# A change to a kernel

A Trainium2 kernel in raw Bass. Each change is traced through the code before it is run; then its result is given, and at the end why.

## The inputs

From the reference program:

~~~python
kernel_name = 'mk_gnn_preln_d1_gnn_r8_358d78'
_drawn_inputs = setup_inputs
def setup_inputs(seed: int=0):
    np.random.seed(seed)
    _w = jnp.asarray
    def _rec_inputs():
        import jax
        import jax.numpy as jnp
        _gk = jax.random.key(seed)
        x = -4.129e-05 + 1 * jax.random.normal(jax.random.fold_in(_gk, 1), (6250, 128), jnp.float32)
        src = jax.random.randint(jax.random.fold_in(_gk, 2), (200000,), 0, 6250, jnp.int32)
        dst = jax.random.randint(jax.random.fold_in(_gk, 3), (200000,), 0, 6250, jnp.int32)
        _o = jnp.argsort(dst, stable=True)
        src = src[_o]
        dst = dst[_o]
        edge_type_16 = jax.random.randint(jax.random.fold_in(_gk, 12), (200000,), 0, 16, jnp.int32)
        return (x, src, dst, edge_type_16)
    x, src, dst, edge_type_16 = _rec_inputs()
    def _L0_gnn_setup():
        import jax, jax.numpy as jnp
        import numpy as np
        N_NODES = 6250
        N_REL = 16
        EMB = 128
        N_BASES = 16
        N_EDGES = 125000
        key = jax.random.key(seed)
        ks = jax.random.split(key, 9)
        src = jax.random.randint(ks[0], (N_EDGES,), 0, N_NODES)
        rel = jax.random.randint(ks[1], (N_EDGES,), 0, N_REL)
        dst = jax.random.randint(ks[2], (N_EDGES,), 0, N_NODES)
        embeddings = jax.random.normal(ks[3], (N_NODES, EMB), dtype=jnp.float32)
        tokeys = jax.random.normal(ks[4], (EMB, EMB), dtype=jnp.float32) / np.sqrt(EMB)
        toqueries = jax.random.normal(ks[5], (EMB, EMB), dtype=jnp.float32) / np.sqrt(EMB)
        relations = jax.random.normal(ks[6], (N_REL, EMB), dtype=jnp.float32)
        comps = jax.random.normal(ks[7], (N_REL, N_BASES), dtype=jnp.float32) / np.sqrt(N_BASES)
        bases_w = jax.random.normal(ks[8], (N_BASES, EMB, EMB), dtype=jnp.float32) / np.sqrt(EMB)
        return {'src': src, 'rel': rel, 'dst': dst, 'embeddings': embeddings, 'tokeys': tokeys, 'toqueries': toqueries, 'relations': relations, 'comps': comps, 'bases_w': bases_w}
    _L0_gnn_all = _L0_gnn_setup()
    _L0_gnn_in = {k: v for k, v in _L0_gnn_all.items() if k in ('tokeys', 'toqueries', 'relations', 'comps', 'bases_w')}
    del _L0_gnn_all
    return {'x': x, 'src': src, 'dst': dst, 'edge_type_16': edge_type_16, 'L0_gnn_tokeys': _L0_gnn_in['tokeys'], 'L0_gnn_toqueries': _L0_gnn_in['toqueries'], 'L0_gnn_relations': _L0_gnn_in['relations'], 'L0_gnn_comps': _L0_gnn_in['comps'], 'L0_gnn_bases_w': _L0_gnn_in['bases_w']}
def setup_inputs(seed=0):
    import zlib
    import numpy as np
    out = dict(_drawn_inputs(seed))
    spreads = {}
    factors = {}
    for name, (base, spread) in spreads.items():
        noise = np.random.default_rng([zlib.crc32(name.encode()), seed]).standard_normal(out[name].shape)
        drawn = base * np.exp(spread * noise) if base else spread * noise
        out[name] = jnp.asarray(drawn.astype(out[name].dtype))
    for name, factor in factors.items():
        out[name] = (out[name] * factor).astype(out[name].dtype)
    return out
~~~

## The kernel

This version passes the check below. Parts that the changes do not touch are left out, as marked.

~~~python
from contextlib import ExitStack
import concourse.bass as bass
from concourse import mybir
from concourse.alu_op_type import AluOpType as ALU
ACT = mybir.ActivationFunctionType
AX = mybir.AxisListType
F32 = mybir.dt.float32
F16 = mybir.dt.float16
BF16 = mybir.dt.bfloat16
I32 = mybir.dt.int32
P = 128
EMB = 128
EPS = 1e-5
def program(nc, x, src, dst, rel, tokeys, toqueries, relations, comps, bases_w, out):
    N = x.shape[0]
    E = src.shape[0]
    R = relations.shape[0]
    NBASE = comps.shape[1]
    assert R == 16 and NBASE == 16 and x.shape[1] == EMB
    NB = -(-N // P)
    LASTN = N - (NB - 1) * P
    EP = 125
    NCOL = E // EP
# ... lines 24 to 43 stand in the diff
        def sem(name):
            return ctx.enter_context(nc.semaphore(name))
        bank = [ctx.enter_context(nc.psum_tensor(f"bank{i}", [P, 512], F32)) for i in range(8)]
        arena = sb("arena", [P, 3 * G * EMB], F32)
        Q = P // NBASE
        bases = arena[:, 0:EMB * EMB // Q].rearrange("p (h j) -> p h j", j=EMB)
        Gbuf = [arena[:, p * G * EMB:(p + 1) * G * EMB].rearrange("p (k i) -> p k i", k=G) for p in range(2)]
        OW = arena[:, 2 * G * EMB:3 * G * EMB].rearrange("p (k n) -> p k n", k=G)
        marks = arena[0:NB, 2 * G * EMB:3 * G * EMB]
        stage = sb("stage", [P, 8192], F32)
# ... lines 54 to 60 stand in the diff
        gen_nloc = stage[0:EP, 0:NCOL]
        gen_rel = stage[0:EP, NCOL:2 * NCOL]
        gen_cnt = stage[:, 4 * NCOL:4 * NCOL + NB * R]
        gen_cnt_half = [gen_cnt[:, k * HALF:(k + 1) * HALF] for k in range(2)]
        gen_w = stage[:, 4 * NCOL + NB * R:4 * NCOL + 2 * NB * R]
# ... lines 66 to 71 left out
        X = sb("X", [P, NB, EMB], F32)
# ... lines 73 to 78 left out
        q2 = sb("q2", [EP, NCOL, 2], F16)
# ... lines 80 to 82 left out
        iotaS = sb("iotaS", [EP, WIN], F16)
        iotaN = sb("iotaN", [P, P], BF16)
        identf = sb("identf", [P, P], F32)
        ident4k = sb("ident4k", [P, P], F16)
        ident16 = sb("ident16", [P, P], F16)
        identb = sb("identb", [P, P], BF16)
# ... lines 89 to 98 stand in the diff
        PAY = [pay_all[0:EP, p, :].rearrange("p (t x b) -> p t x b", t=TC, x=2) for p in range(2)]
        late = pay_all[:, :, :].rearrange("p a b -> p (a b)")
# ... lines 101 to 112 stand in the diff
        relT = sb("relT", [P, R], F32)
        compsT = sb("compsT", [NBASE, R], F32)
        spread = sb("spread", [NBASE, NBASE, P // NBASE], F32)
        QI = sb("QI", [P, 2], I32)
# ... lines 117 to 121 left out
        HT = [sb(f"HT{p}", [P, P], F32) for p in range(2)]
        SO = sb("SO", [P, 2 * P], F32)
        PR = [sb(f"PR{p}", [P, P], F32) for p in range(2)]
        V = sb("V", [P, NB, R], F32)
# ... lines 126 to 132 stand in the diff
        RI = sb("RI", [P, G], I32)
        IDX = [sb(f"IDX{p}", [P, G], I32) for p in range(2)]
        NLI = sb("NLI", [P, 2, G], I32)
        NLF = sb("NLF", [P, G], BF16)
        INV = sb("INV", [P, G], F32)
        RRF = sb("RRF", [P, G], BF16)
# ... lines 139 to 150 left out
        gen_bucket, gen_bw = small[:, 0:NB], small[:, 64:64 + NB]
        gen_r, gen_we = small[:, 128:128 + R], small[:, 160:161]
        gen_node = PR[0][0:EP, :]
        gen_nodeT = HT[0][:, 0:EP]
# ... lines 155 to 162 stand in the diff
            g_sum_mm g_added g_out g_stored""".split()
        s = {n: sem("s_" + n) for n in names}
        zst = [s["zst0"], s["zst1"]]
        rl = [s["rl0"], s["rl1"]]
# ... lines 167 to 170 left out
        def over_t(ap, n):
            return ap.unsqueeze(2).broadcast_to([ap.shape[0], ap.shape[1], n])
        def over_b(ap, n):
            return ap.unsqueeze(1).broadcast_to([ap.shape[0], n, *ap.shape[1:]])
        def pairs(ap):
# ... lines 176 to 185 stand in the diff
        TPB = (5, 6, 7)
        LKB = ((0, 1), (6, 7))
        def run_steps(eng, step, last):
            for i in range(4):
                step(i, i % 2)
            with eng.Fori(2, (NB - 1) // 2) as j:
                step(j * 2, 0)
                step(j * 2 + 1, 1)
            for i in range(NB - 1, last + 1):
                step(i, i % 2)
        def dyn(i):
            return not isinstance(i, int)
        block = ctx.enter_context(nc.Block())
        @block.sync
        def _(sp):
            ev = lambda a: a.rearrange("(p c) -> p c", p=EP)
            for k, a in enumerate((src, dst, rel)):
                sp.dma_start(raw[k][0:EK, :], ev(a)[0:EK, :]).then_inc(s["edges_in"], 16)
                sp.dma_start(raw[k][EK:EP, :], ev(a)[EK:EP, :]).then_inc(s["edges_in"], 16)
            for k in range(4):
                sp.dma_start(X[:, XB[k]:XB[k + 1], :], x[XB[k] * P:XB[k + 1] * P, :].rearrange("(b p) i -> p b i", p=P))\
                    .then_inc(x_in[k], 16)
                if k == 0:
                    sp.dma_start(bases.rearrange("p h j -> p (h j)"), bases_w.rearrange("b (q h) j -> (b q) (h j)", q=Q))\
                        .then_inc(s["bases_in"], 16)
            sp.wait_ge(s["const"], 1)
            LK = LASTN // 16 * 16
            sp.dma_start(X[0:LK, NB - 1, :], x[(NB - 1) * P:(NB - 1) * P + LK, :]).then_inc(x_in[4], 16)
# ... lines 214 to 220 stand in the diff
                sp.dma_start(zr, ZS[par][0:n, :]).then_inc(zst[par], 16)
            LOW = (HOLE - 1) // P // 2
            with sp.Fori(0, LOW) as j:
                store_z(j * 2, 0, 0)
                store_z(j * 2 + 1, 1, 0)
            with sp.Fori(LOW, (NB - 1) // 2) as j:
                store_z(j * 2, 0, 2)
                store_z(j * 2 + 1, 1, 2)
            store_z(NB - 1, 0, 2, LASTN)
            sp.wait_ge(s["scat"], NCH * 16)
# ... lines 231 to 246 stand in the diff
                    bucket(j * 2 + 2, 0)
                    bucket(j * 2 + 3, 1)
                bucket(NB - 1, 0)
                store_out(NB - 2, 1)
                store_out(NB - 1, 0, LASTN)
                sp.wait_ge(ost[0], 16 * ((NB + 1) // 2))
                sp.wait_ge(ost[1], 16 * (NB // 2))
            with sp.If(bad > 0):
                sp.wait_ge(zst[0], 16 * ((NB + 1) // 2))
                sp.wait_ge(zst[1], 16 * (NB // 2))
                for k, a in enumerate((src, dst, rel)):
                    sp.dma_start(raw[k], ev(a)).then_inc(s["g_edges"], 16)
                sp.wait_ge(s["g_out"], 1)
                sp.dma_start(out[0:(NB - 1) * P, :].rearrange("(b p) i -> p b i", p=P), X[:, 0:NB - 1, :])\
                    .then_inc(s["g_stored"], 16)
                sp.dma_start(out[(NB - 1) * P:N, :], X[0:LASTN, NB - 1, :]).then_inc(s["g_stored"], 16)
                sp.wait_ge(s["g_stored"], 32)
        @block.gpsimd
        def _(pool):
# ... lines 266 to 268 left out
            g.drain().then_inc(s["const"], 1)
            g.iota(iotaB[:], [[1, NBP]], base=0, channel_multiplier=0, allow_small_or_imprecise_dtypes=True)
            g.iota(iotaS[:], [[1, WIN]], base=0, channel_multiplier=0, allow_small_or_imprecise_dtypes=True)
            g.iota(iotaN[:], [[1, P]], base=0, channel_multiplier=0, allow_small_or_imprecise_dtypes=True)
            g.memset(identf[:], 0.0)
            g.memset(ident4k[:], 0.0)
            g.memset(ident16[:], 0.0)
            g.memset(identb[:], 0.0)
# ... lines 277 to 282 stand in the diff
            g.memset(epsc[:], EPS)
            g.iota(POSI[:], [[0, 1]], base=0, channel_multiplier=STRIDE)
            g.drain().then_inc(s["const"], 1)
            pool.wait_ge(s["const"], 2)
            g.tensor_copy(POS[:, 0:1], POSI[:])
            for t, fill in ((identf, 1.0), (ident4k, 4096.0), (ident16, 1.0), (identb, 1.0)):
                g.affine_select(out=t[:], in_=t[:], compare_op=ALU.not_equal, fill=fill, base=0,
                                pattern=[[-1, P]], channel_multiplier=1)
            g.affine_select(out=spread[:], in_=spread[:], compare_op=ALU.not_equal, fill=1.0, base=0,
                            pattern=[[1, NBASE], [0, Q]], channel_multiplier=-1)
            g.affine_select(out=before16[:], in_=before16[:], compare_op=ALU.is_gt, fill=0.0, base=0,
# ... lines 294 to 302 stand in the diff
                g.memset(Gbuf[p], 0.0).then_inc(s["marks_sb"], 1)
            def chunk_counts(i, par):
                pool.wait_ge(s["ncount"], i + 1)
                if dyn(i) or i >= 1:
                    pool.wait_ge(s["pos"], i)
                g.tensor_tensor(POS[:, bass.ds(i + 1, 1)], POS[:, bass.ds(i, 1)], COUNT[:, bass.ds(i, 1)], ALU.add)\
                    .then_inc(s["pos"], 1)
            def window_index(i, par):
                if dyn(i) or i >= 2:
                    pool.wait_ge(s["scat"], i * 16 - 16)
                g.tensor_copy(IDXW[par][:], POS[:, bass.ds(i, 1)]).then_inc(s["idxw"], 1)
            def scatter(i, par):
                pool.wait_ge(s["rec_sb"], i + 1)
                pool.wait_ge(s["idxw"], i + 1)
                if dyn(i) or i >= 1:
                    pool.wait_ge(s["scat"], i * 16)
# ... lines 319 to 325 stand in the diff
                if dyn(i) or i >= 2:
                    pool.wait_ge(s["rec_mm"], i - 1)
                g.tensor_tensor(PR[par][:], SO[:, 0:P], SO[:, P:2 * P], ALU.mult).then_inc(s["prod"], 1)
            def step(i, par):
# ... lines 330 to 339 left out
            pool.wait_ge(s["zrow"], 16)
            pool.wait_ge(s["nt_row"], 1)
            bad = pool.value_load(ROWI[0:1, 3 * NB:3 * NB + 1], min_val=0, max_val=16 * NB)
            with pool.If(bad < 1):
                def gather(b, par):
# ... lines 345 to 348 left out
                    pool.sem_inc(s["pool_go"], 1)
# ... lines 350 to 367 left out
            with pool.If(bad > 0):
                with pool.Fori(0, NCOL) as t:
                    pool.wait_ge(s["g_idx"], t + 1)
                    pool.sem_inc(s["pool_go"], 1)
# ... lines 372 to 374 left out
        def _(dve):
            v = nc.vector
            cnt = {}
            def chain(ins, name):
                cnt[name] = cnt.get(name, 0) + 1
                ins.then_inc(s[name], 1)
                dve.wait_ge(s[name], cnt[name])
# ... lines 382 to 390 left out
            chain(v.tensor_scalar(DST, DST, 1, None, ALU.bitwise_and), "edge")
            v.scalar_tensor_tensor(out=B, in0=DST, scalar=BIG, in1=B, op0=ALU.mult, op1=ALU.add).then_inc(s["edges_done"], 1)
            dve.wait_ge(s["const"], 4)
            chain(v.tensor_scalar(QI[:, 1:2], QI[:, 0:1], Q - 1, None, ALU.bitwise_and), "edge")
            chain(v.tensor_copy(stats[:, 0, 0:1], QI[:, 1:2]), "edge")
            chain(v.tensor_scalar(qmask[:], iotaN[:, 0:Q], stats[:, 0, 0:1], None, ALU.is_equal), "edge")
# ... lines 397 to 423 stand in the diff
                v.bn_stats(stats[:, b, :], X[:, b, :]).then_inc(s["stat"], 1)
            for b in range(NB):
                dve.wait_ge(s["stat"], b + 1)
                v.bn_aggr(mv[:, b, :], stats[:, b, :]).then_inc(s["varr"], 1)
            dve.wait_ge(s["stdd"], 1)
            v.reciprocal(rstd[:], std[:]).then_inc(s["ln"], 1)
            dve.wait_ge(s["ln"], 1)
            v.scalar_tensor_tensor(out=shift[:], in0=mv[:, :, 0], scalar=-1.0, in1=rstd[:], op0=ALU.mult, op1=ALU.mult)\
                .then_inc(s["ln"], 1)
            def payload(i, par, k):
                if dyn(i) or i >= 2:
                    dve.wait_ge(s["d_mm"], i - 1)
                half = (hi2, lo2)[k]
                v.tensor_tensor(PAY[par][:, :, k, :].rearrange("p t (c two) -> p t c two", two=2),
# ... lines 438 to 498 stand in the diff
                def records(b):
                    dve.wait_ge(s["rl_t"], b + 1)
                    if dyn(b) or b >= 1:
                        dve.wait_ge(s["dec"], b * 2)
                        dve.wait_ge(s["idx"], b)
                    v.tensor_copy(RI[:], bank[3][:, 0:G]).then_inc(s["ri"], 1)
                def tables(b, par):
# ... lines 506 to 511 left out
                    v.tensor_scalar(INV[:], RI[:], float(SENT), float(R), ALU.is_equal, ALU.mult).then_inc(s["inv"], 1)
# ... lines 513 to 518 left out
                    v.tensor_tensor(RRF[:], NLI[:, 1, :], INV[:], ALU.add).then_inc(s["rrf"], 1)
# ... lines 520 to 545 left out
                def weights(b, par):
                    dve.wait_ge(s["cs"], b + 1)
                    base = 10 * b
# ... lines 549 to 564 left out
                    for h in range(2):
                        half = slice(64 * h, 64 * h + 64)
# ... lines 567 to 683 left out
        def _(act):
# ... lines 685 to 690 left out
            a.copy(KQT[:].rearrange("p x k -> p (x k)"), bank[4][:, 0:256]).then_inc(s["kq_sb"], 1)
            act.wait_ge(s["kq_t"], 2)
            a.copy(relT[:], bank[5][:, 0:R]).then_inc(s["kq_sb"], 1)
            a.copy(compsT[:], bank[5][0:NBASE, 64:64 + R]).then_inc(s["kq_sb"], 1)
            for k, (half, whole, low) in enumerate(((q2, raw[3], 0.0), (hi2, raw[0], -BIG), (lo2, raw[4], -BIG))):
                act.wait_ge(s["edges_done"], k + 1)
                for c in range(2):
                    a.activation(half[:, :, c], whole, ACT.Copy, bias=low).then_inc(s["dup"], 1)
# ... lines 699 to 703 left out
            act.wait_ge(s["varr"], NB)
            act.wait_ge(s["const"], 4)
            a.activation(std[:], mv[:, :, 1], ACT.Sqrt, bias=epsc[:, 0:1]).then_inc(s["stdd"], 1)
            def normalise(i):
                if dyn(i) or i >= 1:
                    act.wait_ge(s["th"], i)
                a.activation(H[:], X[:, bass.ds(i, 1), :].rearrange("p a i -> p (a i)"), ACT.Identity,
                             bias=shift[:, bass.ds(i, 1)], scale=rstd[:, bass.ds(i, 1)]).then_inc(s["h"], 1)
            def relu_ht(i, par):
                act.wait_ge(s["th"], i + 1)
# ... lines 714 to 728 stand in the diff
                    act.wait_ge(s["prod"], i)
                a.copy(SO[:], bank[6][:, 0:2 * P]).then_inc(s["so_sb"], 1)
            def copy_d(i, par):
# ... lines 732 to 743 stand in the diff
                else:
                    a.copy(stats[0:1, 0, 0:1], stats[0:1, 0, 1:2]).then_inc(s["v"], 1)
            def copy_z(i, par):
                for k in range(4):
                    act.wait_ge(s["z_mm"], i * 4 + k + 1)
                    if k == 0 and (dyn(i) or i >= 2):
                        act.wait_ge(zst[par], z_total(i))
                    a.copy(ZS[par][:, k * 512:(k + 1) * 512], bank[4 + k % 2][:, :]).then_inc(s["z_sb"], 1)
            tot = {}
# ... lines 753 to 764 stand in the diff
                if dyn(i) or i + 1 < NB:
# ... lines 766 to 771 stand in the diff
                step(i, i % 2, (i // 2) * 16)
            with act.Fori(2, (NB - 1) // 2) as j:
                step(j * 2, 0, j * 16)
                step(j * 2 + 1, 1, j * 16)
            for i in range(NB - 1, NCH + 2):
                step(i, i % 2, (i // 2) * 16)
            act.wait_ge(s["nt_row"], 1)
            bad = act.value_load(ROWI[0:1, 3 * NB:3 * NB + 1], min_val=0, max_val=16 * NB)
            with act.If(bad < 1):
                def spread_relations(b, par):
# ... lines 782 to 784 left out
                    a.copy(ORD[:], OHR[par][:].unsqueeze(2).broadcast_to([P, G, 4, R])).then_inc(s["ord"], 1)
# ... lines 786 to 802 left out
            with act.If(bad > 0):
                with act.Fori(0, NCOL) as t:
                    act.wait_ge(s["g_turn_mm"], t + 1)
                    a.copy(gen_nodeT, bank[6][:, 0:EP]).then_inc(s["g_turned"], 1)
        @block.tensor
        def _(pe):
            t_ = nc.tensor
            pe.wait_ge(s["const"], 4)
            pe.wait_ge(s["w_in"], 64)
            t_.transpose(bank[4][:, 0:P], wload[:, 0, :], identf[:])
            t_.transpose(bank[4][:, P:2 * P], wload[:, 1, :], identf[:]).then_inc(s["kq_t"], 1)
# ... lines 814 to 821 left out
            for h in range(EMB // Q):
                mm = t_.matmul(bank[h // 4][:, (h % 4) * Q * R:(h % 4 + 1) * Q * R], bases[:, h, :],
                               compsD[:].rearrange("p q r -> p (q r)"), start=(h % 4 == 0), stop=True, skip_group_check=True)
# ... lines 825 to 853 stand in the diff
                    pe.wait_ge(s["so_sb"], i)
                t_.transpose(bank[6][:, 0:P], H[:], identf[:]).then_inc(s["th"], 1)
            def compact(i, par):
                pe.wait_ge(s["ohs"], i + 1)
# ... lines 858 to 870 stand in the diff
                t_.matmul(bank[6][:, 0:P], KQT[:, 0, :], HT[par][:], start=True, stop=True)
                t_.matmul(bank[6][:, P:2 * P], KQT[:, 1, :], HT[par][:], start=True, stop=True)\
                    .then_inc(s["so_mm"], 1)
            def messages(i, par):
                for k in range(4):
                    if dyn(i) or i >= 1 or k >= 2:
                        pe.wait_ge(s["z_sb"], i * 4 + k - 1)
                    t_.matmul(bank[4 + k % 2][:, :], HT[par][:], WT[:, 4 * k:4 * k + 4, :].rearrange("p r i -> p (r i)"),
                              start=True, stop=True).then_inc(s["z_mm"], 1)
            def records(i, par):
                pe.wait_ge(s["d_sb"], i + 1)
                if dyn(i) or i >= 1:
                    pe.wait_ge(s["rec_sb"], i)
                    pe.wait_ge(s["v"], i)
# ... lines 885 to 909 stand in the diff
            t_.matmul(bank[3][0:1, 3 * NB:3 * NB + 1], NT[:, 4:5], upto16[:, NB - 1:NB], start=True, stop=True)\
                .then_inc(s["nt_mm"], 1)
            pe.wait_ge(s["nt_row"], 1)
            bad = pe.value_load(ROWI[0:1, 3 * NB:3 * NB + 1], min_val=0, max_val=16 * NB)
            with pe.If(bad < 1):
                def turn_records(b, par, rl_total):
# ... lines 916 to 920 left out
                    pe.sem_inc(s["pe_go"], 1)
                    t_.transpose(bank[3][:, 0:G], RL[par][:], identf[0:G, 0:G]).then_inc(s["rl_t"], 1)
                def tables(b, par):
# ... lines 924 to 927 left out
                    for k in range(9):
                        n = min(8, G - k // 2 * 8)
                        mm = t_.matmul(bank[k % 2][0:n * R, :],
# ... lines 931 to 933 left out
                    mm.then_inc(s["cnt"], 1)
# ... lines 935 to 937 left out
                    for k in range(G // 2):
                        mm = t_.transpose(bank[TPB[k // 8]][:, :].bitcast(BF16)[:, k % 8 * P:(k % 8 + 1) * P],
# ... lines 940 to 949 left out
                def lookups(b):
                    pe.wait_ge(s["oht"], b * 3 + 3)
                    pe.wait_ge(s["bd"], b * 2 + 2)
                    for k in range(5):
                        if k >= 2:
                            pe.wait_ge(s["ow"], b * 9 + 2 * k - 2)
                        for m in range(4 if k < 4 else 2):
                            mm = t_.matmul(bank[LKB[k % 2][m // 2]][:, m % 2 * 2 * P:(m % 2 + 1) * 2 * P], ORT[:, 4 * k + m, :],
# ... lines 958 to 960 left out
                def aggregate(b, par):
# ... lines 962 to 966 left out
                    for k in range(G):
                        mm = t_.matmul(bank[2][:, 0:EMB], OW[:, k, :], Gbuf[par][:, k, :],
# ... lines 969 to 988 left out
            with pe.If(bad > 0):
                with pe.Fori(0, NCOL) as t:
                    pe.wait_ge(s["g_mask"], t * 4 + 4)
                    pe.wait_ge(s["g_counted"], t * 2 + 2)
                    for k in range(2):
                        mm = t_.matmul(bank[k][:, 0:HALF], gen_node, gen_br_flat[:, k * HALF:(k + 1) * HALF],
# ... lines 995 to 997 left out
                with pe.Fori(0, NCOL) as t:
# ... lines 999 to 1001 left out
                    for k in range(2):
                        mm = t_.matmul(bank[k][0:EP, 0:HALF], gen_nodeT, gen_w[:, k * HALF:(k + 1) * HALF],
# ... lines 1004 to 1028 left out
~~~

## The check

Each version is built for the chip and then run in the instruction-level simulator with its race detector on. The run must end, and the outputs must be finite and agree with the reference within bounds. A version can fail by a data race, a semaphore race, a deadlock, NaN or inf, wrong values, a read of memory that it has not written, or a refusal by the build. The simulator fills memory that was never written with NaN and refuses most reads of bytes that still belong to an earlier tile. The race detector takes semaphore waits and drains, with what follows from them, as order. Queue order serves between TensorE's matmuls and transposes, except in the row-tile case below; on another engine it does not order a compute instruction's write after an earlier compute instruction's read, whatever the distance. It also counts as data races, when nothing orders them, two engines on one PSUM bank and 32-partition quadrant, reads included; two matmuls from different row tiles of one tiling mode into one bank and quadrant; and two Pool instructions in which different Q7 cores both read or both write the same 16 partitions, the cores being counted from each operand's start partition. A wait on an engine's compute instruction covers its earlier compute instructions. Most reads of SBUF or PSUM bytes last written under another tensor's name are refused, padding included.

## Change 1, to the kernel above

~~~diff
--- before.py
+++ after.py
@@ -24,20 +24,26 @@
     TC = 32
     NCH = NCOL // TC
     assert E == EP * NCOL and NCOL == NCH * TC
-    WIN = 128
+    WIN = 80
     G = 36
     BCAP = G * P
     STRIDE = 2 * BCAP
     FLOOR = 32
-    NREC = NB * STRIDE + -(-E // P) * P + P
     BIG = 2048.0
     NBP = NB + NB % 2
+    NS = 2 * NBP
+    HC = TC // 2
+    GW = 8
+    NG = HC // GW
+    NREC = NS * STRIDE + P * WIN
     HOLE = int(2 * BIG) + 1
     SENT = HOLE << 11
     ZROWS = max(N, HOLE + 1) * R + 2 * R
     EK = EP // 16 * 16
     Z = nc.dram_tensor("Z_messages", (ZROWS, EMB), F32, kind="Internal").ap()
     stream = nc.dram_tensor("bucket_streams", (NREC // P, P), F32, kind="Internal").ap()
+    flat = stream.rearrange("(o a) p -> o (a p)", o=1)
+    by_window = stream.rearrange("a p -> (a p)").rearrange("(a w) -> a w", w=WIN)
     with ExitStack() as ctx:
         def sb(name, shape, dt):
             return ctx.enter_context(nc.sbuf_tensor(name, shape, dt))
@@ -54,7 +60,7 @@
         raw = [stage[0:EP, k * NCOL:(k + 1) * NCOL].bitcast(I32) for k in range(5)]
         ZS = [stage[:, p * 2048:(p + 1) * 2048] for p in range(2)]
         OHS = [stage[0:EP, 4096 + p * 2048:4096 + (p + 1) * 2048].bitcast(F16)
-               .rearrange("p (t s) -> p t s", s=WIN) for p in range(2)]
+               [:, 0:TC * WIN].rearrange("p (t s) -> p t s", s=WIN) for p in range(2)]
         OHN = [stage[:, p * G * 64:(p + 1) * G * 64].bitcast(BF16).rearrange("p (k n) -> p k n", k=G) for p in range(2)]
         HALF = NB * R // 2
         GCH = -(-NB * EMB // 512)
@@ -89,10 +95,11 @@
         before16 = sb("before16", [EP, EP], F16)
         ones16 = sb("ones16", [EP, 1], F16)
         OHB = [sb(f"OHB{p}", [EP, TC, NBP], F16) for p in range(2)]
-        TREE = [sb(f"TREE{p}", [EP, TC - 1, NBP], F16) for p in range(2)]
-        PFS = sb("PFS", [EP, TC, NBP], F16)
+        S8 = sb("S8", [EP, NG, NS], F16)
+        BT = [sb(f"BT{p}", [EP, 2, NG, NBP], F16) for p in range(2)]
+        LOC2 = sb("LOC2", [EP, NCOL, 2], F16)
         M = sb("M", [EP, TC, NBP], F16)
-        COUNT = sb("COUNT", [NB, NCH], F32)
+        COUNT = sb("COUNT", [NS, NCH], F32)
         RK16 = sb("RK16", [EP, TC], F16)
         RK2 = sb("RK2", [EP, TC, 2], F16)
         pay_all = sb("pay_all", [P, 2, TC * 2 * NBP], F16)
@@ -101,12 +108,15 @@
         ORT = late[:, 0:G // 2 * P].bitcast(BF16).rearrange("p (k e) -> p k e", e=P)
         BD = late[:, G // 2 * P:G // 2 * P + 2 * P].bitcast(BF16).rearrange("p (t n) -> p t n", t=2)
         own8 = late[:, G // 2 * P + 2 * P:G // 2 * P + 2 * P + 16 * P].bitcast(F32).rearrange("p (t n) -> p t n", t=8)
-        DS = [sb(f"DS{p}", [P, 2 * NBP], F16) for p in range(2)]
-        REC = [sb(f"REC{p}", [NB, WIN], F32) for p in range(2)]
-        POS = sb("POS", [NB, NCH + 1], F32)
-        POSI = sb("POSI", [NB, 1], I32)
-        MX = sb("MX", [NB, 1], F32)
-        IDXW = [sb(f"IDXW{p}", [NB, 1], I32) for p in range(2)]
+        same = [pay_all[0:EP, p, 0:2 * NCOL // GW * (GW - 1)] for p in range(2)]
+        DS = [sb(f"DS{p}", [WIN, 2 * NS], F16) for p in range(2)]
+        REC = [sb(f"REC{p}", [NS, WIN], F32) for p in range(2)]
+        POS = sb("POS", [NS, NCH + 1], F32)
+        POSI = sb("POSI", [NS, 1], I32)
+        MX = sb("MX", [NS, 1], F32)
+        ENDS = sb("ENDS", [NS, 2], F32)
+        both = sb("both", [NS, NB], F32)
+        IDXW = [sb(f"IDXW{p}", [NS, 1], I32) for p in range(2)]
         wload = sb("wload", [P, 2, EMB], F32)
         rload = sb("rload", [R, EMB + NBASE], F32)
         KQT = sb("KQT", [P, 2, EMB], F32)
@@ -126,7 +136,7 @@
         zrow = sb("zrow", [2 * R, EMB], F32)
         NT = sb("NT", [NB, 6], F32)
         NTI = sb("NTI", [NB, 2], I32)
-        ROWI = sb("ROWI", [1, 3 * NB + 1], I32)
+        ROWI = sb("ROWI", [1, 4 * NB + 1], I32)
         upto16 = sb("upto16", [NB, NB], F32)
         PARI = sb("PARI", [NB, 2], I32)
         RL = [sb(f"RL{p}", [G, P], F32) for p in range(2)]
@@ -155,8 +165,8 @@
         gen_rows = SO[0:EP, 0:EMB]
         gen_idx = RI[0:EP, 0:1]
         names = """const x_in0 x_in1 x_in2 x_in3 x_in4 w_in bases_in edges_in kq_t kq_sb wt_mm wt_sb comps_d edge edges_done
-            dup stat varr stdd ln ohb tree pf pfread ncount own fold m_sum rk ohs idxw mx pos pay d_mm d_sb rec_mm rec_sb scat
-            h th ht so_mm so_sb prod z_mm z_sb zst0 zst1 zrow v nt nt_mm nt_row marks_sb marks_st
+            dup loc stat varr stdd ln ohb s8 s8_sb bt bt_sb ncount own fold half m_sum rk ohs idxw mx pos pay d_mm d_sb rec_mm rec_sb scat
+            h th ht so_mm so_sb prod z_mm z_sb zst0 zst1 zrow v ends ends_mm nt nt_mm nt_row join sp_go marks_sb marks_st
             rl0 rl1 rl_t ri dec nlf idx inv rrf ohn ohr ord vr cnt cm cx cs masks x3 w w3 bd tp oht lk ow gat0 gat1 acc o ost0 ost1
             pool_go pe_go iota_p
             g_edges g_prep g_mask g_cnt_mm g_counted g_idx g_rows g_turn_mm g_turned g_lk g_own g_msg
@@ -176,10 +186,10 @@
             return ap.rearrange("p (c two) -> p c two", two=2)
         def over_pairs(ap, n):
             return ap.unsqueeze(2).broadcast_to([ap.shape[0], ap.shape[1], n, 2])
-        PT = TC // 4
-        PIECES = [(2, 2 * NBP), (1, 0), (7, 0), (0, 0)]
-        NCOUNT = bank[2][0:NB, 508:509]
-        S2, S4, S8, S16, ALL = 0, 16, 24, 28, 30
+        NCOUNT = bank[7][0:NS, 0:1]
+        S8M = bank[0][0:EP, 0:NG * NS]
+        BTM = bank[1][0:EP, 0:NG * NS]
+        DM = bank[2][0:WIN, 0:2 * NS]
         iotaP = bank[4][:, 0:P]
         CNT = bank[3][:, 64:64 + P]
         VT = bank[3][:, 64 + P:64 + 2 * P]
@@ -214,7 +224,7 @@
             sp.dma_start(X[LK:LASTN, NB - 1, :], x[(NB - 1) * P + LK:N, :]).then_inc(x_in[4], 16)
             sp.dma_start(Z[(HOLE - 1) * R:(HOLE + 1) * R, :], zrow[:, :]).then_inc(s["zrow"], 16)
             sp.wait_ge(s["marks_sb"], 1)
-            sp.dma_start(stream[0:NB * STRIDE // P, :].rearrange("(b s) p -> b (s p)", s=STRIDE // P)[:, 0:G * P], marks).then_inc(s["marks_st"], 16)
+            sp.dma_start(stream[NBP * STRIDE // P:(NBP + NB) * STRIDE // P, :].rearrange("(b s) p -> b (s p)", s=STRIDE // P)[:, 0:G * P], marks).then_inc(s["marks_st"], 16)
             def store_z(i, par, skip, n=P):
                 sp.wait_ge(s["z_sb"], i * 4 + 4)
                 zr = Z[bass.ds(i * (P * R) + skip * R, n * R), :].rearrange("(p r) i -> p (r i)", r=R)
@@ -231,16 +241,25 @@
             sp.wait_ge(s["nt_row"], 1)
             bad = sp.value_load(ROWI[0:1, 3 * NB:3 * NB + 1], min_val=0, max_val=16 * NB)
             with sp.If(bad < 1):
+                def join_halves(b):
+                    end = sp.value_load(ROWI[0:1, bass.ds(b + 3 * NB + 1, 1)], min_val=0, max_val=NB * STRIDE + BCAP)
+                    sp.dma_start(flat[:, bass.ds(end, BCAP)], flat[:, bass.ds((b + NBP) * STRIDE, BCAP)]).then_inc(s["join"], 16)
                 def bucket(b, par):
+                    if dyn(b) or b + 1 < NB:
+                        join_halves(b + 1)
                     if dyn(b) or b < NB:
+                        sp.wait_ge(s["join"], b * 16 + 16)
+                        sp.sem_inc(s["sp_go"], 1)
                         if dyn(b) or b >= 2:
                             sp.wait_ge(s["rl_t"], b - 1)
+                            sp.sem_inc(s["sp_go"], 1)
                         sp.dma_start(RL[par][:, :], stream[bass.ds(b * (STRIDE // P), G), :]).then_inc(rl[par], 16)
                     if dyn(b) or b >= 2:
                         store_out(b - 2, par)
                 def store_out(b, par, n=P):
                     sp.wait_ge(s["o"], b + 1)
                     sp.dma_start(out[bass.ds(b * P, n), :], O[par][0:n, :]).then_inc(ost[par], 16)
+                join_halves(0)
                 bucket(0, 0)
                 bucket(1, 1)
                 with sp.Fori(0, (NB - 1) // 2 - 1) as j:
@@ -277,6 +296,7 @@
             g.memset(before16[:], 1.0)
             g.memset(ones16[:], 1.0)
             g.memset(upto16[:], 16.0)
+            g.memset(both[:], 0.0)
             g.memset(spread[:], 0.0)
             g.iota(QI[:, 0:1], [[0, 1]], base=0, channel_multiplier=1)
             g.iota(PARI[:, 0:1], [[0, 1]], base=0, channel_multiplier=1)
@@ -294,9 +314,12 @@
                             pattern=[[1, EP]], channel_multiplier=-1)
             g.affine_select(out=upto16[:], in_=upto16[:], compare_op=ALU.is_ge, fill=0.0, base=0,
                             pattern=[[1, NB]], channel_multiplier=-1)
+            g.affine_select(out=both[:], in_=both[:], compare_op=ALU.not_equal, fill=1.0, base=0,
+                            pattern=[[-1, NB]], channel_multiplier=1)
             g.drain().then_inc(s["const"], 1)
             pool.wait_ge(s["const"], 3)
-            pool.sem_inc(s["const"], 1)
+            g.affine_select(out=both[:], in_=both[:], compare_op=ALU.not_equal, fill=1.0, base=-NBP,
+                            pattern=[[-1, NB]], channel_multiplier=1).then_inc(s["const"], 1)
             g.memset(marks, float(SENT)).then_inc(s["marks_sb"], 1)
             pool.wait_ge(s["wt_mm"], 4)
             for p in range(2):
@@ -319,7 +342,7 @@
                 else:
                     pool.wait_ge(s["marks_st"], 16)
                 pool.sem_inc(s["pool_go"], 1)
-                g.indirect_dma_start(stream, bass.IndirectOffsetOnAxis(IDXW[par][:, 0:1], 1), REC[par][:], None)\
+                g.indirect_dma_start(by_window, bass.IndirectOffsetOnAxis(IDXW[par][:, 0:1], 1), REC[par][:], None)\
                     .then_inc(s["scat"], 16)
             def key_query(i, par):
                 pool.wait_ge(s["so_sb"], i + 1)
@@ -397,27 +420,32 @@
             dve.wait_ge(s["kq_t"], 3)
             chain(v.tensor_copy(compsB[:], bank[5][:, 128:128 + R]), "edge")
             v.tensor_tensor(compsD[:], over_t(qmask[:], R), over_b(compsB[:], Q), ALU.mult).then_inc(s["comps_d"], 1)
-            NODES = ((S2, 16), (S4, 8), (S8, 4), (S16, 2), (ALL, 1))
             def bucket_onehot(i, par):
                 if dyn(i) or i >= 2:
-                    dve.wait_ge(s["m_sum"], i - 1)
-                    dve.wait_ge(s["pf"], i * 4 - 4)
+                    dve.wait_ge(s["own"], i - 1)
+                    dve.wait_ge(s["pay"], i * 2 - 2)
+                    dve.wait_ge(s["s8"], i - 1)
                 v.tensor_tensor(OHB[par][:].rearrange("p t (c two) -> p t c two", two=2), over_b(pairs(iotaB[:]), TC),
                                 over_pairs(q2[:, bass.ds(i * TC, TC), :], NBP // 2), ALU.is_equal).then_inc(s["ohb"], 1)
-                dve.wait_ge(s["ohb"], i + 1)
-                halves = OHB[par][:].rearrange("p (u two) b -> p two u b", two=2)
-                v.tensor_tensor(TREE[par][:, S2:S2 + 16, :], halves[:, 0, :, :], halves[:, 1, :, :], ALU.add)\
-                    .then_inc(s["tree"], 1)
-            def tree_level(i, par, k):
-                (c0, m), (d0, n) = NODES[k - 1:k + 1]
-                halves = TREE[par][:, c0:c0 + m, :].rearrange("p (u two) b -> p two u b", two=2)
-                dve.wait_ge(s["tree"], i * 5 + k)
-                v.tensor_tensor(TREE[par][:, d0:d0 + n, :], halves[:, 0, :, :], halves[:, 1, :, :], ALU.add)\
-                    .then_inc(s["tree"], 1)
             dve.wait_ge(s["dup"], 2)
             bucket_onehot(0, 0)
-            for k in range(1, 5):
-                tree_level(0, 0, k)
+            by_group = lambda ap: ap.rearrange("p (g j) two -> p g j two", j=GW)
+            q_group, local = by_group(q2[:]), by_group(LOC2[:])
+            v.memset(local[:, :, 0, :], 0.0).then_inc(s["loc"], 1)
+            v.tensor_tensor(local[:, :, 1:GW, :], q_group[:, :, 1:GW, :], q_group[:, :, 0:GW - 1, :], ALU.is_equal)\
+                .then_inc(s["loc"], 1)
+            def equal_at(d):
+                return same[d % 2][:, 0:2 * NCOL // GW * (GW - d)].rearrange("p (g j two) -> p g j two", j=GW - d, two=2)
+            for d in range(2, GW + 1):
+                if d < GW:
+                    if d >= 4:
+                        dve.wait_ge(s["loc"], 2 * d - 3)
+                    v.tensor_tensor(equal_at(d), q_group[:, :, d:GW, :], q_group[:, :, 0:GW - d, :], ALU.is_equal)\
+                        .then_inc(s["loc"], 1)
+                if d > 2:
+                    dve.wait_ge(s["loc"], 2 * d - 3)
+                    v.tensor_tensor(local[:, :, d - 1:GW, :], local[:, :, d - 1:GW, :], equal_at(d - 1), ALU.add)\
+                        .then_inc(s["loc"], 1)
             for b in range(NB):
                 if b in XB:
                     dve.wait_ge(x_in[XB.index(b)], 16 if b < NB - 1 else 32)
@@ -438,61 +466,75 @@
                                 OHB[par][:].rearrange("p t (c two) -> p t c two", two=2),
                                 over_pairs(half[:, bass.ds(i * TC, TC), :], NBP // 2), ALU.mult).then_inc(s["pay"], 1)
             def own_prefix(i, par):
-                dve.wait_ge(s["pfread"], i * 4 + 4)
+                dve.wait_ge(s["bt_sb"], i + 1)
                 if dyn(i) or i >= 1:
                     dve.wait_ge(s["m_sum"], i)
-                v.tensor_tensor(M[:], PFS[:], OHB[par][:], ALU.mult).then_inc(s["own"], 1)
+                by_eight = lambda ap: ap.rearrange("p (g j) b -> p g j b", j=GW)
+                v.tensor_tensor(by_eight(M[:]), by_eight(OHB[par][:]),
+                                BT[par][:].rearrange("p h g b -> p (h g) b").unsqueeze(2).broadcast_to([EP, 2 * NG, GW, NBP]),
+                                ALU.mult).then_inc(s["own"], 1)
             def fold(i):
                 dve.wait_ge(s["own"], i + 1)
                 v.tensor_tensor(M[:, :, 24:48], M[:, :, 0:24], M[:, :, 24:48], ALU.add).then_inc(s["fold"], 1)
-            def ranks(i, par):
+            def fold_again(i):
                 dve.wait_ge(s["fold"], i + 1)
+                v.tensor_tensor(M[:, :, 36:48], M[:, :, 24:36], M[:, :, 36:48], ALU.add).then_inc(s["half"], 1)
+            def offsets(i):
+                dve.wait_ge(s["half"], i + 1)
+                if dyn(i) or i >= 1:
+                    dve.wait_ge(s["rk"], i)
+                with nc.allow_low_precision("whole numbers"):
+                    v.tensor_reduce(RK16[:], M[:, :, 36:NBP], AX.X, ALU.add).then_inc(s["m_sum"], 1)
+            def ranks(i):
+                dve.wait_ge(s["m_sum"], i + 1)
                 if dyn(i) or i >= 1:
                     dve.wait_ge(s["ohs"], i)
-                with nc.allow_low_precision("whole numbers"):
-                    v.tensor_reduce(RK16[:], M[:, :, 24:NBP], AX.X, ALU.add).then_inc(s["m_sum"], 1)
-                dve.wait_ge(s["m_sum"], i + 1)
-                v.tensor_copy(RK2[:], RK16[:].unsqueeze(2).broadcast_to([EP, TC, 2])).then_inc(s["rk"], 1)
+                v.tensor_tensor(RK2[:], RK16[:].unsqueeze(2).broadcast_to([EP, TC, 2]), LOC2[:, bass.ds(i * TC, TC), :],
+                                ALU.add).then_inc(s["rk"], 1)
+            def rank_onehot(i, par):
                 dve.wait_ge(s["rk"], i + 1)
                 if dyn(i) or i >= 2:
                     dve.wait_ge(s["d_mm"], i - 1)
                 v.tensor_tensor(OHS[par].rearrange("p t (c two) -> p t c two", two=2), over_b(pairs(iotaS[:]), TC),
                                 over_pairs(RK2[:], WIN // 2), ALU.is_equal).then_inc(s["ohs"], 1)
             def step(i, par):
-                ahead = dyn(i) or i + 1 < NCH
-                if dyn(i) or i < NCH:
-                    if ahead:
-                        bucket_onehot(i + 1, 1 - par)
+                now, past = dyn(i) or i < NCH, dyn(i) or 1 <= i <= NCH
+                if dyn(i) or i + 1 < NCH:
+                    bucket_onehot(i + 1, 1 - par)
+                if now:
+                    own_prefix(i, par)
+                if past:
+                    ranks(i - 1)
+                if now:
+                    fold(i)
+                if past:
+                    rank_onehot(i - 1, 1 - par)
+                if now:
+                    fold_again(i)
                     payload(i, par, 0)
-                    if ahead:
-                        tree_level(i + 1, 1 - par, 1)
                     payload(i, par, 1)
-                    if ahead:
-                        tree_level(i + 1, 1 - par, 2)
-                    own_prefix(i, par)
-                    if ahead:
-                        tree_level(i + 1, 1 - par, 3)
-                    fold(i)
-                    if ahead:
-                        tree_level(i + 1, 1 - par, 4)
-                    ranks(i, par)
+                    offsets(i)
             dve.wait_ge(s["dup"], 6)
-            run_steps(dve, step, NCH + 1)
+            dve.wait_ge(s["loc"], 2 * GW - 2)
+            run_steps(dve, step, NCH)
             dve.wait_ge(s["pos"], NCH)
             v.tensor_reduce(MX[:], COUNT[:], AX.X, ALU.max).then_inc(s["mx"], 1)
+            v.tensor_tensor(ENDS[:, 0:1], POS[:, NCH:NCH + 1], POS[:, 0:1], ALU.subtract).then_inc(s["ends"], 1)
             dve.wait_ge(s["mx"], 1)
-            chain(v.tensor_tensor(NT[:, 0:1], POS[:, NCH:NCH + 1], POS[:, 0:1], ALU.subtract), "nt")
+            v.tensor_scalar(ENDS[:, 1:2], MX[:], float(WIN), None, ALU.is_gt).then_inc(s["ends"], 1)
+            dve.wait_ge(s["ends_mm"], 1)
+            chain(v.tensor_copy(NT[:, 0:1], bank[0][0:NB, 0:1]), "nt")
+            chain(v.tensor_scalar(NT[:, 4:5], bank[0][0:NB, 1:2], 1.0, None, ALU.min), "nt")
             chain(v.tensor_scalar(NTI[:, 0:1], NT[:, 0:1], float(P - 1), None, ALU.add), "nt")
             chain(v.tensor_scalar(NTI[:, 1:2], NTI[:, 0:1], 7, None, ALU.logical_shift_right), "nt")
             chain(v.tensor_scalar(NT[:, 1:2], NTI[:, 1:2], float(FLOOR), None, ALU.max), "nt")
             chain(v.tensor_scalar(PARI[:, 1:2], PARI[:, 0:1], 1, None, ALU.bitwise_and), "nt")
             chain(v.tensor_tensor(NT[:, 3:4], NT[:, 1:2], PARI[:, 1:2], ALU.mult), "nt")
             chain(v.tensor_tensor(NT[:, 2:3], NT[:, 1:2], NT[:, 3:4], ALU.subtract), "nt")
-            chain(v.tensor_scalar(NT[:, 4:5], MX[:], float(WIN), None, ALU.is_gt), "nt")
             chain(v.tensor_scalar(NT[:, 5:6], NT[:, 0:1], float(BCAP), None, ALU.is_ge), "nt")
             chain(v.tensor_tensor(NT[:, 4:5], NT[:, 4:5], NT[:, 5:6], ALU.max), "nt")
             dve.wait_ge(s["nt_mm"], 1)
-            v.tensor_copy(ROWI[:], bank[3][0:1, 0:3 * NB + 1]).then_inc(s["nt_row"], 1)
+            v.tensor_copy(ROWI[:], bank[3][0:1, 0:4 * NB + 1]).then_inc(s["nt_row"], 1)
             dve.wait_ge(s["nt_row"], 1)
             bad = dve.value_load(ROWI[0:1, 3 * NB:3 * NB + 1], min_val=0, max_val=16 * NB)
             with dve.If(bad < 1):
@@ -714,15 +756,18 @@
                 if dyn(i) or i >= 2:
                     act.wait_ge(s["z_mm"], i * 4 - 4)
                 a.activation(HT[par][:], bank[6][:, 0:P], ACT.Relu).then_inc(s["ht"], 1)
+            def copy_sums(i):
+                act.wait_ge(s["s8"], i + 1)
+                if dyn(i) or i >= 1:
+                    act.wait_ge(s["bt"], i)
+                a.copy(S8[:].rearrange("p g s -> p (g s)"), S8M).then_inc(s["s8_sb"], 1)
             def copy_prefix(i, par):
-                for k, (pb, c0) in enumerate(PIECES):
-                    act.wait_ge(s["pf"], i * 4 + k + 1)
-                    if k == 0:
-                        a.copy(COUNT[:, bass.ds(i, 1)], NCOUNT).then_inc(s["ncount"], 1)
-                        if dyn(i) or i >= 1:
-                            act.wait_ge(s["own"], i)
-                    a.copy(PFS[:, PT * k:PT * k + PT, :].rearrange("p t b -> p (t b)"), bank[pb][0:EP, c0:c0 + PT * NBP])\
-                        .then_inc(s["pfread"], 1)
+                act.wait_ge(s["bt"], i + 1)
+                if dyn(i) or i >= 2:
+                    act.wait_ge(s["own"], i - 1)
+                a.copy(BT[par][:].rearrange("p h g b -> p g h b"), BTM.rearrange("p (g h b) -> p g h b", g=NG, h=2))\
+                    .then_inc(s["bt_sb"], 1)
+                a.copy(COUNT[:, bass.ds(i, 1)], NCOUNT).then_inc(s["ncount"], 1)
             def copy_so(i):
                 act.wait_ge(s["so_mm"], i + 1)
                 if dyn(i) or i >= 1:
@@ -732,12 +777,13 @@
                 act.wait_ge(s["d_mm"], i + 1)
                 if dyn(i) or i >= 2:
                     act.wait_ge(s["rec_mm"], i - 1)
-                a.copy(DS[par][:], bank[2][:, 0:2 * NBP]).then_inc(s["d_sb"], 1)
+                a.copy(DS[par][:].rearrange("p (x h b) -> p h x b", x=2, h=2), DM.rearrange("p (h x b) -> p h x b", x=2, h=2))\
+                    .then_inc(s["d_sb"], 1)
             def copy_rec(i, par):
                 act.wait_ge(s["rec_mm"], i + 1)
                 if dyn(i) or i >= 2:
                     act.wait_ge(s["scat"], i * 16 - 16)
-                a.activation(REC[par][:], bank[3][0:NB, 0:WIN], ACT.Copy, bias=BIG * 4097).then_inc(s["rec_sb"], 1)
+                a.activation(REC[par][:], bank[3][0:NS, 0:WIN], ACT.Copy, bias=BIG * 4097).then_inc(s["rec_sb"], 1)
                 if dyn(i) or i < NB:
                     a.activation(V[:, bass.ds(i, 1), :].rearrange("p a r -> p (a r)"), bank[3][:, 256:256 + R],
                                  ACT.Exp, scale=1.0 / EMB).then_inc(s["v"], 1)
@@ -753,12 +799,15 @@
             z_total = lambda i: tot["z"]
             def step(i, par, zt):
                 tot["z"] = zt
-                if dyn(i) or i < NCH:
-                    copy_prefix(i, par)
+                ahead = dyn(i) or i + 1 < NCH
                 if dyn(i) or i < NB:
                     relu_ht(i, par)
+                if ahead:
+                    copy_sums(i + 1)
                 if dyn(i) or 1 <= i <= NCH:
                     copy_d(i - 1, 1 - par)
+                if ahead:
+                    copy_prefix(i + 1, 1 - par)
                 if dyn(i) or i < NB:
                     copy_so(i)
                     copy_z(i, par)
@@ -766,6 +815,8 @@
                     normalise(i + 1)
                 if dyn(i) or 2 <= i:
                     copy_rec(i - 2, par)
+            copy_sums(0)
+            copy_prefix(0, 0)
             act.wait_ge(s["ln"], 2)
             normalise(0)
             for i in range(4):
@@ -825,29 +876,27 @@
                 if h % 4 == 3:
                     mm.then_inc(s["wt_mm"], 1)
             pe.wait_ge(s["wt_sb"], 16)
-            def prefix(i, par):
-                pe.wait_ge(s["tree"], i * 5 + 5)
+            eye = ident16[0:EP, 0:EP]
+            def sums(i, par):
+                pe.wait_ge(s["ohb"], i + 1)
+                if dyn(i) or i >= 1:
+                    pe.wait_ge(s["s8_sb"], i)
+                for j in range(GW):
+                    mm = t_.matmul(S8M, eye, OHB[par][:].rearrange("p (h g j) b -> p j g h b", h=2, g=NG)[:, j, :, :, :],
+                                   start=(j == 0), stop=(j == GW - 1))
+                mm.then_inc(s["s8"], 1)
+            def prefix(i):
+                pe.wait_ge(s["s8_sb"], i + 1)
                 if dyn(i) or i >= 1:
                     pe.wait_ge(s["ncount"], i)
-                if dyn(i) or i >= 2:
-                    pe.wait_ge(s["d_sb"], i - 1)
-                t_.matmul(NCOUNT, TREE[par][:, ALL, 0:NB], ones16[:], start=True, stop=True)
-                tree, eye = TREE[par], ident16[0:EP, 0:EP]
-                for k, (pb, c0) in enumerate(PIECES):
-                    if dyn(i) or i >= 1:
-                        pe.wait_ge(s["pfread"], i * 4 - 3 + k)
-                    o = bank[pb][0:EP, c0:c0 + PT * NBP]
-                    t_.matmul(o, before16[:], over_b(tree[:, ALL, :], PT), start=True, stop=False)
-                    for node in ((), (S8,), (S16,), (S16, S8 + 2))[k]:
-                        t_.matmul(o, eye, over_b(tree[:, node, :], PT), start=False, stop=False)
-                    at = o.rearrange("p (t b) -> p t b", b=NBP)
-                    t_.matmul(at[:, 4:8, :], eye, over_b(tree[:, S4 + 2 * k, :], 4), start=False, stop=False)
-                    t_.matmul(at.rearrange("p (g j) b -> p g j b", j=4)[:, :, 2:4, :], eye,
-                              tree[:, S2 + 4 * k:S2 + 4 * k + 4, :].rearrange("p (g two) b -> p g two b", two=2)[:, :, 0, :]
-                              .unsqueeze(2).broadcast_to([EP, 2, 2, NBP]), start=False, stop=False)
-                    t_.matmul(at.rearrange("p (u two) b -> p u two b", two=2)[:, :, 1, :], eye,
-                              OHB[par][:, PT * k:PT * k + PT, :].rearrange("p (u two) b -> p u two b", two=2)[:, :, 0, :],
-                              start=False, stop=True).then_inc(s["pf"], 1)
+                    pe.wait_ge(s["bt_sb"], i)
+                for k in range(NG):
+                    t_.matmul(NCOUNT, S8[:, k, :], ones16[:], start=(k == 0), stop=(k == NG - 1))
+                for k in range(NG):
+                    t_.matmul(BTM, before16[:], over_b(S8[:, k, :], NG), start=(k == 0), stop=False)
+                for k in range(1, NG):
+                    mm = t_.matmul(BTM[:, k * NS:(k + 1) * NS], eye, S8[:, k - 1, :], start=False, stop=(k == NG - 1))
+                mm.then_inc(s["bt"], 1)
             def transpose_h(i):
                 pe.wait_ge(s["h"], i + 1)
                 if dyn(i) or i >= 1:
@@ -858,13 +907,11 @@
                 pe.wait_ge(s["pay"], i * 2 + 2)
                 if dyn(i) or i >= 1:
                     pe.wait_ge(s["d_sb"], i)
-                if dyn(i) or i + 1 < NCH:
-                    pe.wait_ge(s["pfread"], i * 4 + 5)
-                    pe.wait_ge(s["ncount"], i + 2)
                 for t in range(TC):
-                    mm = t_.matmul(bank[2][:, 0:2 * NBP], OHS[par][:, t, :],
+                    h = t // HC
+                    mm = t_.matmul(DM[:, h * NS:(h + 1) * NS], OHS[par][:, t, :],
                                    PAY[par][:, t, :, :].rearrange("p x b -> p (x b)"),
-                                   start=(t == 0), stop=(t == TC - 1))
+                                   start=(t % HC == 0), stop=(t % HC == HC - 1))
                 mm.then_inc(s["d_mm"], 1)
             def keys_queries(i, par):
                 pe.wait_ge(s["ht"], i + 1)
@@ -885,25 +932,35 @@
                 if dyn(i) or i < NB:
                     pe.wait_ge(s["prod"], i + 1)
                     t_.matmul(bank[3][:, 256:256 + R], PR[par][:], relT[:], start=True, stop=True)
-                t_.matmul(bank[3][0:NB, 0:WIN], DS[par][:, 0:NB], ident4k[:], start=True, stop=False)
-                t_.matmul(bank[3][0:NB, 0:WIN], DS[par][:, NBP:NBP + NB], ident16[:], start=False, stop=True)\
+                t_.matmul(bank[3][0:NS, 0:WIN], DS[par][:, 0:NS], ident4k[0:WIN, 0:WIN], start=True, stop=False)
+                t_.matmul(bank[3][0:NS, 0:WIN], DS[par][:, NS:2 * NS], ident16[0:WIN, 0:WIN], start=False, stop=True)\
                     .then_inc(s["rec_mm"], 1)
             def step(i, par):
-                if dyn(i) or i < NCH:
-                    prefix(i, par)
+                ahead = dyn(i) or i + 1 < NCH
                 if dyn(i) or i < NB:
                     transpose_h(i)
+                if ahead:
+                    sums(i + 1, 1 - par)
                 if dyn(i) or 1 <= i <= NCH:
                     compact(i - 1, 1 - par)
                 if dyn(i) or i < NB:
                     keys_queries(i, par)
+                if ahead:
+                    prefix(i + 1)
+                if dyn(i) or i < NB:
                     messages(i, par)
                 if dyn(i) or 2 <= i:
                     records(i - 2, par)
+            sums(0, 0)
+            prefix(0)
             run_steps(pe, step, NCH + 1)
+            pe.wait_ge(s["s8_sb"], NCH)
+            pe.wait_ge(s["ends"], 2)
+            t_.matmul(bank[0][0:NB, 0:2], both[:], ENDS[:], start=True, stop=True).then_inc(s["ends_mm"], 1)
             pe.wait_ge(s["rec_sb"], NCH)
             pe.wait_ge(s["v"], NCH)
             pe.wait_ge(s["nt"], 10)
+            t_.transpose(bank[3][0:1, 3 * NB + 1:4 * NB + 1], POS[0:NB, NCH:NCH + 1], identf[0:NB, 0:NB])
             t_.matmul(bank[3][0:1, 0:NB], NT[:, 1:2], identf[0:NB, 0:NB], start=True, stop=True)
             for p in range(2):
                 t_.matmul(bank[3][0:1, (1 + p) * NB:(2 + p) * NB], NT[:, 2 + p:3 + p], upto16[:], start=True, stop=True)
~~~

### Trace

1. Hunks in order.
   - Constants: WIN 80, NS=100, HC=16, GW=8, NG=2, NREC, views `flat` and `by_window`.
   - OHS is cut to TC*WIN. TREE and PFS go; S8, BT, LOC2, `same`, ENDS and `both` come; DS, REC, POS, COUNT, IDXW are resized.
   - ROWI grows to 4*NB+1. New semaphores: loc, s8, s8_sb, bt, bt_sb, half, ends, ends_mm, join, sp_go.
   - PSUM: NCOUNT in bank 7, S8M in bank 0, BTM in bank 1, DM in bank 2.
   - SP: marks target moves; `join_halves` is added with `join` waits.
   - Pool: `both` is built; the scatter goes through `by_window`.
   - DVE: local ranks, two folds, new step order, ENDS/NT code.
   - ACT: copy_sums, copy_prefix, copy_d, copy_rec. PE: sums, prefix, compact, records, ends matmul, POS transpose.

2. Sizes. NB=49, NBP=50, NCOL=1600, NCH=50, BCAP=4608, STRIDE=9216. NREC = 921600+10240 = 931840, which 128 divides into 7280 and 80 into 11648. Marks use rows 3600 to 7128, inside 7280. OHS takes 2560 of 4096 halves. `same` takes 2800 of 3200. SBUF: TREE and PFS free 9400 bytes a partition; LOC2, S8 and BT add 7600. DS and REC do not grow. Closed.

3. Local ranks: are the waits right? The memset makes loc 1, d=1 makes 2, the d=2 compare makes 3. At d=3 the compare makes 4, `wait_ge(loc, 3)` covers the d=2 compare, and the add makes 5. At d=4 the wait is 5, so the reader of `same[0]` has finished before it is rewritten; compare 6, add 7. At d=7 the wait is 11, then 12 and 13. At d=8 the wait is 13, add 14 = 2*GW-2, waited for before any payload writes pay_all. Each add of `equal_at(d - 1)` counts equal buckets at distance d-1 inside the group of eight. Closed.

4. Prefix. The sums matmul reads OHB as (g h b), N=200 into bank 0, counts at most 8. BTM gets strict earlier partitions for both groups, then group 1 gets group 0 of the same partition through eye. BT is stored (h g b), which matches columns t = 8*(2h+g)+j. Rank = BT + LOC2 within half h. Folds: 0:24 into 24:48, then 24:36 into 36:48, and reduce 36:50; all 50 columns are counted. fold, half, m_sum, rk each gate the next reader. The M overwrite waits m_sum i, the RK16 overwrite waits rk i, the RK2 overwrite waits ohs i.

5. Buffer reuse. OHB[par] is rewritten at i after own i-1, pay 2i-2, s8 i-1, which are all its readers. BT[par] waits own i-1. S8 is overwritten after bt i, and since TensorE matmuls complete in program order that covers the NCOUNT reads. Bank 0 is rewritten after s8_sb i; bank 1 after bt_sb i; bank 7 after ncount i. DM waits d_sb i.

6. Does the new step order deadlock? Middle trip i=10: PE sums(11) needs ohb 12, which DVE issues first in step 10. compact(9) needs ohs 10, which comes from rank_onehot(9) in the same DVE step, after own_prefix(10), which needs bt_sb 11 from PE and ACT step 9. ACT copy_sums(11) needs bt 11, given in step 9. ACT copy_prefix(11) follows copy_d(9), as prefix(11) follows compact(9). DVE ends at step 50 with ranks(49). No cycle in printed lines.

7. Records. DM is (h x b); DS stores (x h b), so 0:NS is the high part with ident4k[0:80,0:80] and the rest is the low part. The output is [100, 80]. Empty slots give 2048*4097 = 8390656 = SENT. Mean count per half chunk is about 41 against WIN 80, so the bad branch is not expected.

8. Tail. ENDS passes through `both` (rows b and b+50) into bank 0 after s8_sb 50. The nt chain counts ten links and PE waits 10. The transpose puts POS ends at bank 3 columns 148 to 196, below 256. `both` is finished by the instruction that raises const to 4, after the drain at 3. Closed.

9. Join contents. join(b) copies 4608 records from stream b+50 to the end of stream b. The source holds marks plus second-half windows; with end about 2040 past the base, the 4608 read records are all written and the copy stays inside STRIDE. SP already waited scat 800 before. Sound in values, if completed.

10. Join waits. The lines are `join_halves(b + 1)`, then `sp.wait_ge(s["join"], b * 16 + 16)`, each DMA ending in `.then_inc(s["join"], 16)`. First trip: join_halves(0) is issued; bucket(0, 0) issues join_halves(1); then the wait is join >= 16. No wait stands between the two issues, so both copies are in flight on one semaphore.

11. Does queue order save this? The Trainium skill's page on DMA says a DMA's 16 comes as separate increments from engines that finish independently, that completion is not FIFO per issuing engine, and that two in-flight DMAs sharing one semaphore can satisfy a wait before the first has landed. So 16 can be, say, 12 from join 0 and 4 from join 1.

12. Middle trip: bucket(20) issues join 21 and waits 336. The earlier wait only fixed 320, so 16 increments of join 20 and 16 of join 21 compete again. For the last, b=48, nothing further is issued and the wait for 784 is full. The fault therefore exists for b = 0 to 47. `sp_go` increments separate waits, not the joins.

13. Other streams for contrast: rl, zst and ost are split by parity, and scatter waits scat i*16 before the next issue, so each keeps one DMA per semaphore. `join` does not. The consequence is also a read of `stream` not ordered after the join write, but the failing object is the wait itself.

14. Weighing: ranks, PSUM reuse, step order and tail all close. The join wait is met by increments of either of two DMAs on every schedule, starting with bucket 0, ahead of any dependent data comparison. The forecast is a semaphore race on `join`, with the data race on `stream` as the lesser alternative.

Verdict before the run: it fails with a semaphore race (chance of passing: 12 in 100).

### Result

The version failed with a semaphore race.

~~~text
SemaphoreRace: SP (I-183) waits for semaphore $160 s_join >= 16, which can be met by SP (I-169) (incremented it to 16) and also by SP (I-181) (incremented it to 32): on hardware the wait may pass after either.
~~~

## Trying a fix

Step 10 found it: I-183 is bucket 0's wait for `join` at 16; I-169 and I-181 are the copies of `join_halves(0)` and `join_halves(1)`, reaching 16 and 32. Each wait must precede the next copy's issue. No other printed stream repeats the slip.

~~~diff
--- before.py
+++ after.py
@@ -246,9 +246,9 @@
                     sp.dma_start(flat[:, bass.ds(end, BCAP)], flat[:, bass.ds((b + NBP) * STRIDE, BCAP)]).then_inc(s["join"], 16)
                 def bucket(b, par):
-                    if dyn(b) or b + 1 < NB:
-                        join_halves(b + 1)
                     if dyn(b) or b < NB:
                         sp.wait_ge(s["join"], b * 16 + 16)
                         sp.sem_inc(s["sp_go"], 1)
+                        if dyn(b) or b + 1 < NB:
+                            join_halves(b + 1)
                         if dyn(b) or b >= 2:
                             sp.wait_ge(s["rl_t"], b - 1)
~~~

Every increment of copy b + 1 is now ordered after the wait for copy b, and the counts stay 16 per bucket up to 784. Copy b + 1 writes from stream b + 1 onward, while the `RL` load beside it reads only 4608 records of stream b, so the two stay disjoint. No wait is added in a circle. The remaining risk is a fault in the bucket phase, which the early stop hid and part of whose lines are left out. Chance of passing: 82 in 100.

The patched version passed the check.

The pass confirms that ordering each join's wait before the next copy cures the fault; the patched version was not run on a chip. It gives up the overlap of joins b and b + 1, while join b + 1 can still overlap the `RL` load of b. "Each wait must precede the next copy's issue" is too strong: a pair of semaphores by parity, as in `rl`, is another place to mend.

## Why change 1 failed

Two DMAs in flight on one semaphore can fill a wait before the earlier has landed: the Trainium skill's DMA page gives the rule. Before the change no load depended on such a copy: the `RL` loads followed `sp.wait_ge(s["scat"], NCH * 16)`, the full count of the scatters. A chip would be harmed too, since the `RL` load could read `stream` before join b landed.

The trace in hindsight. The forecast was right. Step 10 decided it, and step 11 gave the rule.

Step 2 is false in "DS and REC do not grow": each DS row goes from 100 to 200 halves, 200 to 400 bytes, while each REC row falls from 512 to 320 bytes. Over both buffers the net is 16 bytes more, so space still closes.

Step 6 says "DVE ends at step 50 with ranks(49)"; `rank_onehot(49)` follows it.

Step 12 says "16 increments of join 20 and 16 of join 21 compete"; join 19 can be open too, since 320 was awaited with join 20 already issued.

The lesser fault named, the `RL` load unordered after the join's write to `stream`, is absent from the patched version. Its pass also settles the simulator doubts of steps 3 to 9.

To carry over. When a prefetching DMA is added on one running semaphore, list for each wait the increments that it does not count. The wait is sound if each of them is ordered after the wait, or after the increments that the wait counts.
